# A change to a kernel

A Trainium2 kernel in Tile for eight cores. Each change is traced through the code before it is run; then its result is given, and at the end why.

## The inputs

From the reference program:

~~~python
kernel_name = 'mk_recurrent_d1_jaxref_r8_e7a584'
_drawn_inputs = setup_float32
def setup_float32(seed: int=0):
    np.random.seed(seed)
    _w = jnp.asarray
    def _L0_attn_setup():
        import jax, jax.numpy as jnp
        import numpy as np
        DIM = 512
        N_HEADS = 32
        HEAD_DIM = DIM // N_HEADS
        key = jax.random.key(0)
        k0, k1, k2, k3, k4 = jax.random.split(key, 5)
        B, T = (2, 256)
        x = jax.random.normal(k0, (B, T, DIM), dtype=jnp.float32)
        s = 1.0 / np.sqrt(DIM)
        wq = jax.random.normal(k1, (DIM, DIM), dtype=jnp.float32) * s
        wk = jax.random.normal(k2, (DIM, HEAD_DIM), dtype=jnp.float32) * s
        wv = jax.random.normal(k3, (DIM, HEAD_DIM), dtype=jnp.float32) * s
        wo = jax.random.normal(k4, (DIM, DIM), dtype=jnp.float32) * s
        return {'x': x, 'wq': wq, 'wk': wk, 'wv': wv, 'wo': wo}
    _L0_attn_in = _L0_attn_setup()
    def _L0_ffn_setup():
        import jax, jax.numpy as jnp
        import numpy as np
        THRESHOLD = 3.0
        def _ste_quant_rows(a):
            scale = jnp.max(jnp.abs(a), axis=-1, keepdims=True) / 127.0
            scale = jnp.maximum(scale, 1e-08)
            q = jnp.clip(jnp.round(a / scale), -127.0, 127.0) * scale
            return a + jax.lax.stop_gradient(q - a)
        def _linear8bit(x, W, b):
            col_max = jnp.max(jnp.abs(x), axis=tuple(range(x.ndim - 1)))
            outlier = col_max > THRESHOLD
            x_in = jnp.where(outlier, 0.0, x)
            x_out = jnp.where(outlier, x, 0.0)
            y = _ste_quant_rows(x_in) @ _ste_quant_rows(W).T
            y = y + x_out @ W.T + b
            return y
        key = jax.random.key(0)
        k1, k2, k3, k4, k5 = jax.random.split(key, 5)
        dim1, dim2 = (512, 2048)
        x = jax.random.normal(k1, (4, 256, dim1), dtype=jnp.float32)
        W1 = jax.random.normal(k2, (dim2, dim1), dtype=jnp.float32) * 0.02
        b1 = jax.random.normal(k3, (dim2,), dtype=jnp.float32) * 0.01
        W2 = jax.random.normal(k4, (dim1, dim2), dtype=jnp.float32) * 0.02
        b2 = jax.random.normal(k5, (dim1,), dtype=jnp.float32) * 0.01
        return {'x': x, 'W1': W1, 'b1': b1, 'W2': W2, 'b2': b2}
    _L0_ffn_in = _L0_ffn_setup()
    _d = {'L0_attn_x': _L0_attn_in['x'], 'L0_attn_wq': _L0_attn_in['wq'], 'L0_attn_wk': _L0_attn_in['wk'], 'L0_attn_wv': _L0_attn_in['wv'], 'L0_attn_wo': _L0_attn_in['wo'], 'L0_ffn_W1': _L0_ffn_in['W1'], 'L0_ffn_b1': _L0_ffn_in['b1'], 'L0_ffn_W2': _L0_ffn_in['W2'], 'L0_ffn_b2': _L0_ffn_in['b2']}
    _x0 = _d['L0_attn_x']
    _d['L0_attn_x'] = jax.random.normal(jax.random.fold_in(jax.random.key(0), 1), (4, 512, 512), dtype=_x0.dtype)
    del _x0
    return _d
def setup_float32(seed=0):
    import zlib
    import numpy as np
    out = dict(_drawn_inputs(seed))
    spreads = {}
    factors = {'L0_ffn_b1': 64.0, 'L0_ffn_b2': 62.185}
    for name, (base, spread) in spreads.items():
        noise = np.random.default_rng([zlib.crc32(name.encode()), seed]).standard_normal(out[name].shape)
        drawn = base * np.exp(spread * noise) if base else spread * noise
        out[name] = jnp.asarray(drawn.astype(out[name].dtype))
    for name, factor in factors.items():
        out[name] = (out[name] * factor).astype(out[name].dtype)
    return out
def setup_inputs():
    return {k: jnp.asarray(v).astype(jnp.bfloat16) for k, v in setup_float32(0).items()}
~~~

## The kernel

This version passes the check below.

~~~python
from concourse import mybir
import concourse.bass as bass
from concourse.libnrt import ArmIdentity
from concourse.replica_groups import get_cc_xor_peer_info
ACT = mybir.ActivationFunctionType
OP = mybir.AluOpType
AX = mybir.AxisListType
BF = mybir.dt.bfloat16
F32 = mybir.dt.float32
I16 = mybir.dt.int16
MAGIC = 12582912.0
G8 = [list(range(8))]
def input_shard_spec():
    return {
        "L0_attn_x": (("core_a", "core_b"), None, None),
        "L0_ffn_W1": (("core_a", "core_b", "hbm"), None),
        "L0_ffn_W2": (("core_a", "core_b", "hbm"), None),
    }
def arrivals(arm):
    return sum(get_cc_xor_peer_info(arm.logical + r, r, node_id_4=arm.node_id_4).peer_dma_mask.bit_count()
               for r in range(1, 8))
def kernel(tc, ins, outs):
    nc = tc.nc
    x_d = ins["L0_attn_x"][:, :, :]
    wq_d = ins["L0_attn_wq"][:, :]
    wk_d = ins["L0_attn_wk"][:, :]
    wv_d = ins["L0_attn_wv"][:, :]
    wo_d = ins["L0_attn_wo"][:, :]
    w1_d = ins["L0_ffn_W1"][:, :]
    b1_d = ins["L0_ffn_b1"]
    w2_d = ins["L0_ffn_W2"][:, :]
    b2_d = ins["L0_ffn_b2"]
    out_d = outs[0][:, :, :]
    pid = nc.partition_id()
    par = pid % 2
    E = mybir.EngineType
    with (
        tc.sbuf_pool(name="const", bufs=1) as cp,
        tc.sbuf_pool(name="work", bufs=1) as wp,
        tc.sbuf_pool(name="attn", bufs=2) as ap,
        tc.sbuf_pool(name="prob", bufs=8) as pp,
        tc.psum_pool(name="psS", bufs=2) as psS,
        tc.psum_pool(name="psO", bufs=1) as psO,
        tc.psum_pool(name="psM", bufs=2) as psM,
    ):
        xsrc = x_d.rearrange("o (h j s) c -> (o j) h s c", h=2, s=2)
        xt = wp.tile([128, 2, 2, 512], BF, name="xt")
        for h in range(2):
            nc.sync.dma_start(out=xt[:, h], in_=xsrc[:, h])
        w1 = wp.tile([128, 2, 512], BF, name="w1")
        nc.sync.dma_start(out=w1[:], in_=w1_d.rearrange("(t p) c -> p t c", p=128))
        wq = wp.tile([128, 4, 512], BF, name="wq")
        nc.sync.dma_start(out=wq[:], in_=wq_d.rearrange("(t p) d -> p t d", p=128))
        wkv = wp.tile([128, 4, 2, 16], BF, name="wkv")
        nc.sync.dma_start(out=wkv[:, :, 0], in_=wk_d.rearrange("(t p) d -> p t d", p=128))
        nc.sync.dma_start(out=wkv[:, :, 1], in_=wv_d.rearrange("(t p) d -> p t d", p=128))
        w2 = wp.tile([128, 1024], BF, name="w2")
        nc.sync.dma_start(out=w2[:], in_=w2_d.rearrange("o (h i) -> (o h) i", h=2))
        b1n = cp.tile([16, 128], BF, name="b1n")
        wo = wp.tile([128, 4, 512], BF, name="wo")
        b2bc = cp.tile([128, 512], BF, name="b2bc")
        cm1 = wp.tile([128, 4], F32, name="cm1")
        cm1a = wp.tile([128, 8, 4], F32, name="cm1a")
        cm2 = wp.tile([128, 16], F32, name="cm2")
        cm2a = wp.tile([128, 8, 16], F32, name="cm2a")
        w1s = [wp.tile([128, 4, 128], BF, name=f"w1s{i}") for i in range(2)]
        w1a = [wp.tile([128, 8, 4, 128], BF, name=f"w1a{i}") for i in range(2)]
        w2s = wp.tile([128, 64, 16], BF, name="w2s")
        w2a = wp.tile([128, 8, 64, 16], BF, name="w2a")
        oa = [wp.tile([128, 8, 512], BF, name=f"oa{i}") for i in range(2)]
        shared = [cm1a[:], cm2a[:], w1a[0][:], w1a[1][:], w2a[:], oa[0][:], oa[1][:]]
        with (
            tc.collective(replica_groups=G8, shared_outs=shared, sems=8) as cc,
            tc.manual_schedule(engines={E.PE, E.DVE, E.Activation, E.Pool}),
        ):
            def gather(i, dst, src, pat):
                inc = cc.remote_dma_broadcast_einops(dst, src, remote_sem=cc.sems[i], repeat=pat)
                cc.wait_inc(cc.sems[i], inc, acquire=[dst])
            eps = cp.tile([128, 1], F32, name="eps")
            nc.vector.memset(eps[:], 1e-5)
            one1 = cp.tile([1, 1], F32, name="one1")
            nc.vector.memset(one1[:], 1.0)
            mhalf = cp.tile([128, 2], F32, name="mhalf")
            nc.vector.memset(mhalf[:], -0.5)
            zz = cp.tile([128, 512], BF, name="zz")
            nc.gpsimd.memset(zz[:].bitcast(F32), 0.0)
            pwarm = psS.tile([128, 512], F32, name="pwarm", tag="s")
            def keep_warm(n):
                for _ in range(n):
                    nc.tensor.matmul(pwarm[:], lhsT=zz[:, 0:128], rhs=zz[:], start=True, stop=True)
            nc.sync.dma_start(out=b1n[:], in_=b1_d.rearrange("(i p) -> i p", p=128))
            nc.sync.dma_start(out=wo[:], in_=wo_d.rearrange("(t p) d -> p t d", p=128))
            nc.sync.dma_start(out=b2bc[:], in_=b2_d[None, :].to_broadcast([128, 512]))
            warm = cp.tile([128, 1], F32, name="warm")
            nc.scalar.activation(warm[:], eps[:], ACT.Sqrt)
            idf = cp.tile([128, 128], F32, name="idf")
            nc.gpsimd.memset(idf[:], 0.0)
            nc.gpsimd.affine_select(out=idf[:], in_=idf[:], compare_op=OP.not_equal, fill=1.0, base=0,
                                    pattern=[[-1, 128]], channel_multiplier=1)
            wkp = wp.tile([128, 4, 4, 32], BF, name="wkp")
            nc.vector.memset(wkp[:], 0.0)
            vz = wp.tile([128, 4, 48], BF, name="vz")
            nc.vector.memset(vz[:], 0.0)
            idb = cp.tile([128, 128], BF, name="idb")
            nidb = cp.tile([128, 128], BF, name="nidb")
            nc.vector.tensor_copy(idb[:], idf[:])
            nc.vector.tensor_scalar(out=nidb[:], in0=idf[:], scalar1=-1.0, scalar2=None, op0=OP.mult)
            mk2 = cp.tile([128, 2, 64], BF, name="mk2")
            nc.gpsimd.memset(mk2[:], 1.0)
            for par_v in range(2):
                nc.gpsimd.affine_select(out=mk2[0:64, par_v], in_=mk2[0:64, par_v], compare_op=OP.is_ge, fill=0.0,
                                        base=0, pattern=[[1, 64]], channel_multiplier=-1)
                nc.gpsimd.affine_select(out=mk2[64:128, par_v], in_=mk2[64:128, par_v], compare_op=OP.is_ge, fill=0.0,
                                        base=par_v - 1, pattern=[[1, 64]], channel_multiplier=-1)
            mk = cp.tile([128, 64], BF, name="mk")
            oz = cp.tile([128, 64], BF, name="oz")
            nc.gpsimd.memset(oz[:], 0.0)
            nc.gpsimd.memset(oz[:, 31:32], 1.0)
            oz0 = cp.tile([128, 32], BF, name="oz0")
            nc.gpsimd.memset(oz0[:], 1.0)
            nc.gpsimd.memset(oz0[:, 1:8], 0.0)
            wqp = wp.tile([128, 4, 8, 4, 32], BF, name="wqp")
            nc.gpsimd.memset(wqp[:].bitcast(F32), 0.0)
            sel = cp.tile([128, 4, 4, 2, 16], BF, name="sel")
            r16 = cp.tile([128, 1], F32, name="r16")
            nc.gpsimd.memset(r16[:], 0.0)
            for i in range(4):
                nc.gpsimd.affine_select(out=r16[:], in_=r16[:], compare_op=OP.not_equal, fill=1.0, base=-16 - 32 * i,
                                        pattern=[[0, 1]], channel_multiplier=1)
            xn = wp.tile([128, 2, 2, 512], BF, name="xn")
            xT = wp.tile([128, 4, 4, 2, 64], BF, name="xT")
            def own(ct):
                return xT[:, ct, :, 0, :]
            tps = {}
            def tokens(s, h):
                return xt[:, h, bass.ds(par if s == 0 else 1 - par, 1), :].rearrange("p s c -> p (s c)")
            def stats(s, h, mv):
                st = wp.tile([128, 6], F32, name=f"st{s}{h}")
                nc.vector.bn_stats(out=st[:], in_=tokens(s, h))
                nc.vector.bn_aggr(out=mv, in_=st[:])
            def transposes(s, h):
                tp = psM.tile([128, 4, 128], BF, name="tp", tag="m")
                tps[s, h] = tp
                for ct in range(4):
                    nc.tensor.transpose(tp[:, ct], xn[:, s, h, ct * 128:(ct + 1) * 128], idb[:])
            def untranspose(s, h):
                nc.scalar.copy(xT[:, :, 2 * h:2 * h + 2, s, :], tps[s, h][:].rearrange("p c (b j) -> p c b j", b=2))
            def row_scale(mx, n, tag):
                sc = wp.tile([n, mx.shape[1]], F32, name=f"sc{tag}")
                iv = wp.tile([n, mx.shape[1]], F32, name=f"iv{tag}")
                nc.vector.tensor_scalar(out=sc[:], in0=mx, scalar1=1.0 / 127.0, scalar2=1e-8, op0=OP.mult, op1=OP.max)
                nc.vector.reciprocal(iv[:], sc[:])
                return sc, iv
            def quant(eng, dst, src, sc, iv, tag, width):
                y = wp.tile([128, width], F32, name=f"y{tag}", tag=f"y{width}")
                eng.tensor_scalar(out=y[:], in0=src, scalar1=iv, scalar2=MAGIC, op0=OP.mult, op1=OP.add)
                eng.tensor_scalar(out=dst, in0=y[:], scalar1=-MAGIC, scalar2=sc, op0=OP.add, op1=OP.mult)
            w1T = wp.tile([128, 2, 4, 128], BF, name="w1T")
            mxw1 = [wp.tile([128, 1], F32, name=f"mxw1{t}") for t in range(2)]
            mv0 = [wp.tile([128, 2], F32, name=f"mv0{h}") for h in range(2)]
            rs0 = [wp.tile([128, 1], F32, name=f"rs0{h}") for h in range(2)]
            q1 = wp.tile([128, 2, 512], BF, name="q1")
            yw1 = wp.tile([128, 2, 512], F32, name="yw1", tag="y4")
            kT = wp.tile([128, 4, 128], BF, name="kT")
            qT = wp.tile([128, 8, 256], BF, name="qT")
            def w1_max(t):
                nc.vector.tensor_reduce(out=mxw1[t][:], in_=w1[:, t], op=OP.max, axis=AX.X, apply_absolute_value=True)
            def normalise(h):
                nc.vector.reciprocal(rs0[h][:], rs0[h][:])
                nc.vector.tensor_scalar(out=xn[:, 0, h], in0=tokens(0, h), scalar1=mv0[h][:, 0:1], scalar2=rs0[h][:],
                                        op0=OP.subtract, op1=OP.mult)
            def w1_transposes(t):
                tp = psO.tile([128, 4, 128], BF, name="tpw", tag="od"[t])
                for ct in range(4):
                    nc.tensor.transpose(tp[:, ct], w1[:, t, ct * 128:(ct + 1) * 128], idb[:])
                return tp
            def w1_delta(t):
                pd = [psO.tile([128, 2, 128], F32, name="pd", tag=tag) for tag in "od"]
                for ct in range(4):
                    c = slice(ct * 128, (ct + 1) * 128)
                    o = pd[ct // 2][:, ct % 2]
                    nc.tensor.matmul(o, lhsT=q1[:, t, c], rhs=idb[:], start=True, stop=False)
                    nc.tensor.matmul(o, lhsT=w1[:, t, c], rhs=nidb[:], start=False, stop=True)
                return pd
            def w1_mix(t, pd):
                dw = wp.tile([128, 2, 128], BF, name=f"dw{t}")
                for ct in range(2):
                    nc.scalar.mul(dw[:, ct], pd[1][:, ct], non1[:, 2 + ct:3 + ct])
                    nc.vector.scalar_tensor_tensor(out=w1s[t][:, ct], in0=pd[0][:, ct], scalar=non1[:, ct:ct + 1],
                                                   in1=w1T[:, t, ct], op0=OP.mult, op1=OP.add)
                return dw
            def round1(eng, dst, src, iv):
                eng.tensor_scalar(out=dst, in0=src, scalar1=iv, scalar2=MAGIC, op0=OP.mult, op1=OP.add)
            def round2(eng, dst, src, sc):
                eng.tensor_scalar(out=dst, in0=src, scalar1=-MAGIC, scalar2=sc, op0=OP.add, op1=OP.mult)
            def q_weights(ct, e):
                src = wq[:, ct].rearrange("p (n e d) -> p n e d", e=2, d=16)[:, :, e]
                (nc.scalar.copy if e else nc.gpsimd.tensor_copy)(
                    wqp[:, ct, 4 * e:4 * e + 4, :, 0:16].rearrange("p g i d -> p (g i) d"), src)
            pqs = {}
            def q_group(g2):
                if g2 == 0:
                    pqs[0] = pqs[1] = psS.tile([128, 2, 2, 256], F32, name="pq", tag="s")
                elif g2 > 1:
                    pqs[g2] = psM.tile([128, 2, 256], F32, name="pq", tag="m")
                for k in range(2):
                    for ct in range(4):
                        o = pqs[g2][:, k] if g2 > 1 else pqs[g2][:, k, g2]
                        nc.tensor.matmul(o, lhsT=wqp[:, ct, 4 * k + g2].rearrange("p i d -> p (i d)"),
                                         rhs=own(ct), start=ct == 0, stop=ct == 3)
            def q_copy(n):
                d = qT[:].rearrange("p (k g) t -> p k g t", k=2)
                nc.scalar.copy(d[:, :, n] if n > 1 else d[:, :, 0:2], pqs[n][:])
            keep_warm(6)
            for h in range(2):
                stats(0, h, mv0[h][:])
                nc.scalar.activation(rs0[h][:], mv0[h][:, 1:2], ACT.Sqrt, bias=eps[:])
            nc.scalar.activation(warm[:], eps[:], ACT.Exp)
            for h in range(2):
                normalise(h)
                transposes(0, h)
                keep_warm(2)
            tpw = [w1_transposes(0)]
            tpw.append(w1_transposes(1))
            cmh = wp.tile([128, 2, 4], F32, name="cmh")
            nc.vector.tensor_reduce(out=cmh[:, 0], in_=tps[0, 0][:], op=OP.max, axis=AX.X, apply_absolute_value=True)
            untranspose(0, 0)
            nc.vector.tensor_reduce(out=cmh[:, 1], in_=tps[0, 1][:], op=OP.max, axis=AX.X, apply_absolute_value=True)
            untranspose(0, 1)
            nc.vector.tensor_tensor(cm1[:], cmh[:, 0], cmh[:, 1], op=OP.max)
            for ct in range(4):
                q_weights(ct, 0)
            gather(0, cm1a[:], cm1[:], "R p f -> S p R f")
            w1_max(0)
            scw10, ivw10 = row_scale(mxw1[0][:], 128, "w10")
            mv1 = wp.tile([128, 2, 2], F32, name="mv1")
            rs1 = wp.tile([128, 2], F32, name="rs1")
            nm1 = wp.tile([128, 2], F32, name="nm1")
            for h in range(2):
                stats(1, h, mv1[:, h])
            nc.vector.tensor_scalar(out=rs1[:], in0=mv1[:, :, 1], scalar1=1e-5, scalar2=None, op0=OP.add)
            round1(nc.gpsimd, yw1[:, 0], w1[:, 0], ivw10[:])
            round2(nc.gpsimd, q1[:, 0], yw1[:, 0], scw10[:])
            nc.gpsimd.tensor_tensor(rs1[:], rs1[:], mhalf[:], op=OP.pow)
            nc.scalar.copy(w1T[:, 0], tpw[0][:])
            for ct in range(4):
                q_weights(ct, 1)
            b1T = wp.tile([128, 16], F32, name="b1T")
            pb1 = psS.tile([128, 16], BF, name="pb1", tag="s")
            nc.tensor.transpose(pb1[:], b1n[:], idb[0:16, 0:16])
            nc.scalar.copy(b1T[:], pb1[:])
            pqn = psS.tile([128, 2, 512], F32, name="pqn", tag="s")
            for t in range(2):
                for ct in range(4):
                    for b in range(2):
                        nc.tensor.matmul(pqn[64 * b:64 * b + 64, t], lhsT=own(ct)[:, 2 * t + b], rhs=wq[:, ct],
                                         start=ct == 0, stop=ct == 3, tile_position=(0, 64 * b))
            n2 = wp.tile([128, 2, 4], F32, name="n2")
            for t in range(2):
                qs = ap.tile([128, 512], F32, name="qs", tag="y")
                nc.scalar.activation(qs[:], pqn[:, t], ACT.Square, accum_out=n2[:, 0, t:t + 1])
            nc.scalar.copy(w1T[:, 1], tpw[1][:])
            q_group(0)
            pd1 = [w1_delta(0)]
            q_group(1)
            def masks(cma, n, tag):
                cg = wp.tile([128, n], F32, name=f"cg{tag}")
                non = wp.tile([128, n], F32, name=f"non{tag}")
                keep = wp.tile([128, n], I16, name=f"keep{tag}")
                nc.vector.tensor_reduce(out=cg[:], in_=cma[:].rearrange("p r f -> p f r"), op=OP.max, axis=AX.X)
                nc.vector.tensor_scalar(out=non[:], in0=cg[:], scalar1=3.0, scalar2=None, op0=OP.is_le)
                nc.vector.tensor_scalar(out=keep[:], in0=cg[:], scalar1=3.0, scalar2=32767.0, op0=OP.is_le, op1=OP.mult)
                return cg, non, keep
            def tokens_max(m, tag):
                tp = psM.tile([128, 2, 128], BF, name="tp", tag="m")
                mx = wp.tile([128, 2], F32, name=f"mx{tag}")
                for t in range(2):
                    nc.tensor.transpose(tp[:, t], m[:, t * 128:(t + 1) * 128], idb[:])
                return tp, mx
            _, non1, keep1 = masks(cm1a, 4, "1")
            nc.vector.scalar_tensor_tensor(out=nm1[:], in0=mv1[:, :, 0], scalar=-1.0, in1=rs1[:], op0=OP.mult, op1=OP.mult)
            nc.scalar.activation(xn[:, 1, 0], tokens(1, 0), ACT.Identity, scale=rs1[:, 0:1], bias=nm1[:, 0:1])
            nc.gpsimd.tensor_scalar(out=xn[:, 1, 1], in0=tokens(1, 1), scalar1=rs1[:, 1:2], scalar2=nm1[:, 1:2],
                                    op0=OP.mult, op1=OP.add)
            for ct in range(4):
                nc.gpsimd.tensor_copy(wkp[:, ct, :, 0:16], wkv[:, ct, 0].unsqueeze(1).to_broadcast([128, 4, 16]))
            transposes(1, 0)
            untranspose(1, 0)
            transposes(1, 1)
            untranspose(1, 1)
            m1 = wp.tile([128, 4, 256], BF, name="m1")
            for ct in range(4):
                nc.vector.tensor_scalar(out=m1[:, ct].rearrange("p (a b) -> p a b", a=4).bitcast(I16),
                                        in0=own(ct).bitcast(I16), scalar1=keep1[:, ct:ct + 1],
                                        scalar2=None, op0=OP.bitwise_and)
            for k in (2, 1):
                nc.vector.tensor_tensor(m1[:, 0:k], m1[:, 0:k], m1[:, k:2 * k], op=OP.max)
            tpx, mxx = tokens_max(m1[:, 0], "x")
            dw = w1_mix(0, pd1[0])
            nc.vector.tensor_reduce(out=mxx[:], in_=tpx[:], op=OP.max, axis=AX.X)
            sc1, iv1 = row_scale(mxx[:], 128, "x")
            nc.vector.tensor_tensor(w1s[0][:, 2:4], dw[:], w1T[:, 0, 2:4], op=OP.add)
            gather(1, w1a[0][:], w1s[0][:], "R p a b -> S p R a b")
            qx = wp.tile([128, 2, 512], BF, name="qx")
            yx = [wp.tile([128, 512], F32, name=f"yx{h}") for h in range(2)]
            xq = wp.tile([128, 4, 256], BF, name="xq")
            for h in range(2):
                round1(nc.vector, yx[h][:], xn[:, 0, h], iv1[:, h:h + 1])
            for h in range(2):
                round2(nc.vector, qx[:, h], yx[h][:], sc1[:, h:h + 1])
            pk = psM.tile([128, 512], F32, name="pk", tag="m")
            for ct in range(4):
                nc.tensor.matmul(pk[:], lhsT=wkp[:, ct].rearrange("p i d -> p (i d)"),
                                 rhs=xT[:, ct].rearrange("p b s j -> p (b s j)"), start=ct == 0, stop=ct == 3)
            nc.scalar.activation(kT[:].rearrange("p b k -> p (b k)"), pk[:], ACT.Identity, bias=r16[:])
            pv = psM.tile([128, 4, 2, 16], F32, name="pv", tag="m")
            for kb in range(4):
                for ct in range(4):
                    nc.tensor.matmul(pv[:, kb].rearrange("p a d -> p (a d)"), lhsT=xT[:, ct, kb].rearrange("p s j -> p (s j)"),
                                     rhs=wkv[:, ct].rearrange("p a d -> p (a d)"), start=ct == 0, stop=ct == 3)
            nc.scalar.copy(vz[:, :, 16:32], pv[:, :, 1])
            ks = wp.tile([128, 4, 16], F32, name="ks")
            nc.scalar.activation(ks[:], pv[:, :, 0], ACT.Square)
            q_copy(0)
            nc.vector.tensor_copy(n2[:, 0, 2:4], n2[:, 0, 0:2])
            nc.vector.tensor_reduce(out=n2[:, 1], in_=ks[:], op=OP.add, axis=AX.X)
            nm = wp.tile([128, 2], F32, name="nm")
            nc.vector.tensor_reduce(out=nm[:], in_=n2[:], op=OP.max, axis=AX.X)
            w1_max(1)
            scw11, ivw11 = row_scale(mxw1[1][:], 128, "w11")
            round1(nc.gpsimd, yw1[:, 1], w1[:, 1], ivw11[:])
            round2(nc.gpsimd, q1[:, 1], yw1[:, 1], scw11[:])
            pdx = [psM.tile([128, 2, 256], F32, name="pdx0", tag="m"), psO.tile([128, 2, 256], F32, name="pdx1", tag="o")]
            for h in range(2):
                for ct in range(4):
                    c = slice(ct * 128, (ct + 1) * 128)
                    o = pdx[ct // 2][:, ct % 2, h * 128:(h + 1) * 128]
                    nc.tensor.matmul(o, lhsT=qx[:, h, c], rhs=idb[:], start=True, stop=False)
                    nc.tensor.matmul(o, lhsT=xn[:, 0, h, c], rhs=nidb[:], start=False, stop=True)
            q_group(2)
            pn = psO.tile([1, 2, 128], F32, name="pn", tag="d")
            for k in range(2):
                nc.tensor.transpose(pn[:, k], nm[:, k:k + 1], idf[:])
            q_group(3)
            dx = wp.tile([128, 2, 256], BF, name="dx")
            for ct in range(2):
                nc.scalar.mul(dx[:, ct], pdx[1][:, ct], non1[:, 2 + ct:3 + ct])
                nc.vector.scalar_tensor_tensor(out=xq[:, ct].rearrange("p (a b) -> p a b", a=4),
                                               in0=pdx[0][:, ct].rearrange("p (a b) -> p a b", a=4),
                                               scalar=non1[:, ct:ct + 1], in1=own(ct), op0=OP.mult, op1=OP.add)
            nc.vector.tensor_tensor(xq[:, 2:4].rearrange("p c (a b) -> p c a b", a=4),
                                    dx[:].rearrange("p c (a b) -> p c a b", a=4), xT[:, 2:4, :, 0, :], op=OP.add)
            big = wp.tile([1, 2], F32, name="big")
            nc.vector.tensor_reduce(out=big[:], in_=pn[:], op=OP.max, axis=AX.X)
            nc.vector.tensor_tensor(big[:, 0:1], big[:, 0:1], big[:, 1:2], op=OP.mult)
            safe = wp.tile([1, 1], mybir.dt.int32, name="safe")
            nc.vector.tensor_scalar(out=safe[:], in0=big[:, 0:1], scalar1=16.0 * 60.0 ** 2, scalar2=None, op0=OP.is_le)
            q_copy(2)
            q_copy(3)
            pd1.append(w1_delta(1))
            dw = w1_mix(1, pd1[1])
            nc.vector.tensor_tensor(w1s[1][:, 2:4], dw[:], w1T[:, 1, 2:4], op=OP.add)
            nc.vector.tensor_copy(mk[:], mk2[:, bass.ds(par, 1), :].rearrange("p s q -> p (s q)"))
            def shift():
                am = wp.tile([128, 2, 4, 2, 64], F32, name="am", tag="m2")
                am1 = wp.tile([128, 2, 2, 4, 64], BF, name="am1", tag="y4")
                nc.gpsimd.memset(am[:], 0.0)
                nc.gpsimd.memset(am1[:], 0.0)
                for t in range(2):
                    nc.gpsimd.affine_select(out=am[:, t, :, 0], in_=am[:, t, :, 0], compare_op=OP.is_ge, fill=-1e38,
                                            base=128 * t, pattern=[[-64, 4], [-1, 64]], channel_multiplier=1)
                    for v in range(2):
                        nc.gpsimd.affine_select(out=am1[:, v, t], in_=am1[:, v, t], compare_op=OP.is_ge, fill=-1e38,
                                                base=128 * t + v - 1, pattern=[[-64, 4], [-1, 64]], channel_multiplier=1)
                    nc.vector.tensor_copy(am[:, t, :, 1], am1[:, bass.ds(par, 1), t].rearrange("p v b j -> p (v b) j"))
                sh = wp.tile([128, 2, 4, 32], BF, name="sh")
                nc.vector.memset(sh[:], 0.0)
                mr = wp.tile([128, 2, 4], F32, name="mr")
                for g in range(8):
                    for t in range(2):
                        for i in range(4):
                            r0 = 32 * i
                            sr = psS.tile([128, 512], F32, name="sr", tag="s")
                            nc.tensor.matmul(sr[:], lhsT=qT[r0:r0 + 17, g, 128 * t:128 * t + 128],
                                             rhs=kT[r0:r0 + 17].rearrange("p b k -> p (b k)"),
                                             start=True, stop=True, tile_position=(r0, 0))
                            sm = ap.tile([128, 512], F32, name="sm", tag="y")
                            nc.vector.tensor_tensor(sm[:], sr[:], am[:, t].rearrange("p b s j -> p (b s j)"), op=OP.add)
                            nc.vector.tensor_reduce(out=mr[:, t, i:i + 1], in_=sm[:], op=OP.max, axis=AX.X)
                    nc.vector.tensor_scalar(out=sh[:, :, :, 16], in0=mr[:], scalar1=-1.0, scalar2=None, op0=OP.mult)
                    st_ = psS.tile([128, 2, 128], BF, name="st_", tag="s")
                    for t in range(2):
                        nc.tensor.transpose(st_[:, t], sh[:, t].rearrange("p i d -> p (i d)"), idb[:])
                    nc.vector.tensor_tensor(qT[:, g], qT[:, g], st_[:].rearrange("p t q -> p (t q)"), op=OP.add)
            hT = wp.tile([128, 16, 256], BF, name="hT")
            phs = {}
            def ffn1(t, rp):
                ffn1_mm(t, rp)
                ffn1_out(t, rp)
            def ffn1_mm(t, rp):
                pool, tag = {2: (psO, "o"), 3: (psO, "d")}.get(t * 4 + rp, (psM, "m"))
                ph = phs[t, rp] = pool.tile([128, 2, 256], F32, name="ph", tag=tag)
                for k in range(2):
                    for ct in range(4):
                        nc.tensor.matmul(ph[:, k], lhsT=w1a[t][:, rp * 2 + k, ct], rhs=xq[:, ct], start=ct == 0, stop=ct == 3)
            def ffn1_out(t, rp):
                ph = phs[t, rp]
                i0 = rp * 4 + t
                for k in range(2):
                    i = i0 + 2 * k
                    if rp % 2:
                        nc.vector.tensor_scalar(out=hT[:, i], in0=ph[:, k], scalar1=b1T[:, i:i + 1], scalar2=None, op0=OP.add)
                    else:
                        nc.scalar.activation(hT[:, i], ph[:, k], ACT.Identity, bias=b1T[:, i:i + 1])
                nc.vector.tensor_reduce(out=cm2[:, i0:i0 + 3:2], in_=hT[:, i0:i0 + 3:2], op=OP.max, axis=AX.X,
                                        apply_absolute_value=True)
            nc.gpsimd.memset(sel[:], 0.0)
            for G in range(4):
                nc.gpsimd.affine_select(out=sel[:, G], in_=sel[:, G], compare_op=OP.not_equal, fill=1.0, base=-G,
                                        pattern=[[-32, 4], [-4, 2], [0, 16]], channel_multiplier=1)
            aT = wp.tile([128, 4, 256], BF, name="aT")
            first = ((0, 64), (0, 0, 0, 64))
            start = ((0, 128), (0, 128, 256, 384))
            nums, dens, probs = {}, {}, {}
            def score(half, G, e, u, kT, qT):
                es = (0, 1) if half == 0 else (e,)
                w = 192 if half == 0 else 448
                s_ = psS.tile([128, 2, 512], F32, name="s", tag="s")
                p = probs[half, G, e, u] = pp.tile([128, 2, len(es), w], BF, name="p", tag=f"p{half}")
                for n, e_ in enumerate(es):
                    for kb in range(len(first[half])):
                        f, c = first[half][kb], n * w + start[half][kb]
                        for v in range(2):
                            r0 = 32 * (2 * u + v)
                            nc.tensor.matmul(s_[:, v, c:c + 128 - f], lhsT=kT[r0:r0 + 17, kb],
                                             rhs=qT[r0:r0 + 17, e_ * 4 + G, 128 * half + f:128 * half + 128],
                                             start=True, stop=True, tile_position=(r0, 0))
                nc.scalar.activation(p[:].rearrange("p v e n -> p v (e n)"), s_[:, :, 0:len(es) * w], ACT.Exp, scale=0.25)
                eng = nc.vector if half == 0 and u else nc.gpsimd
                if half == 0:
                    d = p[:].rearrange("p v e (x q) -> p (v e) x q", q=64)[:, :, 0:3:2, :]
                    m = mk[:].unsqueeze(1).unsqueeze(1).to_broadcast([128, 4, 2, 64])
                else:
                    d = p[:, :, 0].rearrange("p v (x q) -> p v x q", q=64)[:, :, 4:7:2, :]
                    m = mk[:].unsqueeze(1).unsqueeze(1).to_broadcast([128, 2, 2, 64])
                eng.tensor_tensor(d, d, m, op=OP.mult)
            def values(half, G, es):
                if G == 0 and 0 in es:
                    nums[half] = psO.tile([128, 4, 128], F32, name="num", tag="o")
                    dens[half] = psO.tile([128, 128], F32, name="den", tag="d")
                num, den, nkb = nums[half], dens[half], len(first[half])
                for nd in range(2):
                    for e in es:
                        g = e * 4 + G
                        for kb in range(nkb):
                            f, c = first[half][kb], start[half][kb]
                            for i in range(4):
                                u, v = divmod(i, 2)
                                if half == 0:
                                    rhs = probs[0, G, 0, u][:, v, e, c:c + 128 - f]
                                else:
                                    rhs = probs[1, G, e, u][:, v, 0, c:c + 128 - f]
                                beg, end = G == 0 and e == 0 and kb == 0, G == 3 and e == 1 and kb == nkb - 1
                                if nd == 0:
                                    o, lhs = num[32 * i:32 * i + 32, G, f:128], vz[:, kb, 16 - 16 * e:48 - 16 * e]
                                else:
                                    o, lhs = den[32 * i:32 * i + 32, f:128], oz[:, 31 - g:63 - g] if g else oz0[:]
                                nc.tensor.matmul(o, lhsT=lhs, rhs=rhs, start=beg, stop=end, skip_group_check=True,
                                                 tile_position=(0, 32 * i))
            hd = {}
            def heads_copy(half):
                rd = ap.tile([128, 128], BF, name="rd", tag="rd")
                ns = ap.tile([128, 4, 128], F32, name="ns", tag="ns")
                nc.scalar.copy(ns[:], nums[half][:])
                ds = ap.tile([128, 128], F32, name="ds", tag="ds")
                nc.scalar.copy(ds[:], dens[half][:])
                hd[half] = ns, rd, ds
            def heads_recip(half):
                ns, rd, ds = hd[half]
                with nc.allow_low_precision("softmax weights are bf16"):
                    nc.vector.reciprocal(rd[:], ds[:])
            def heads(half):
                ns, rd, ds = hd[half]
                pb = psO.tile([128, 4, 128], F32, name="pb", tag="o")
                for G in range(4):
                    nc.tensor.matmul(pb[:, G], lhsT=sel[:, G].rearrange("p i e d -> p (i e d)"), rhs=rd[:],
                                     start=True, stop=True)
                nc.vector.tensor_tensor(aT[:, :, 128 * half:128 * half + 128], ns[:], pb[:], op=OP.mult)
            def sc0(G):
                for u in range(2):
                    score(0, G, 0, u, kT, qT)
            def sc1(G, e):
                for u in range(2):
                    score(1, G, e, u, kT, qT)
            def val(half, G):
                values(half, G, (0, 1))
            mxw2 = wp.tile([128, 1], F32, name="mxw2")
            q2 = wp.tile([128, 1024], BF, name="q2")
            w2T = wp.tile([128, 64, 16], BF, name="w2T")
            q2T = wp.tile([128, 64, 16], BF, name="q2T")
            mrow = wp.tile([1, 64], F32, name="mrow")
            mrow2 = wp.tile([1, 64, 2], F32, name="mrow2")
            w2x = {}
            def w2_max():
                nc.vector.tensor_reduce(out=mxw2[:], in_=w2[:], op=OP.max, axis=AX.X, apply_absolute_value=True)
            def w2_row():
                w2x["p"] = psO.tile([128, 2, 256], F32, name="prc", tag="d")
                pr = w2x["p"][0:1, 0, 0:128]
                nc.tensor.transpose(pr, mxw2[:], idf[:])
                nc.vector.tensor_reduce(out=mrow[:], in_=pr.rearrange("p (o h) -> p o h", h=2), op=OP.max, axis=AX.X)
                nc.vector.tensor_copy(mrow2[:], mrow[:].unsqueeze(2).to_broadcast([1, 64, 2]))
            def w2_quant():
                pc = w2x["p"][:, 1, 0:1]
                nc.tensor.matmul(pc, lhsT=mrow2[:].rearrange("p o h -> p (o h)"), rhs=one1[:], start=True, stop=True)
                sc, iv = row_scale(pc, 128, "w2")
                yw2 = wp.tile([128, 1024], F32, name="yw2", tag="y4")
                round1(nc.gpsimd, yw2[:], w2[:], iv[:])
                round2(nc.gpsimd, q2[:], yw2[:], sc[:])
            def w2_transposes(src, dst, f):
                tp = psS.tile([128, 8, 128], BF, name="tp", tag="s")
                for i in range(8):
                    nc.tensor.transpose(tp[:, i], src[:, i * 128:(i + 1) * 128], idb[:])
                nc.scalar.mul(dst[:].rearrange("p o (h i) -> p h i o", h=2), tp[:].rearrange("p i (o h) -> p h i o", h=2), f)
            w2_max()
            ffn1_mm(0, 0)
            safe_v = nc.values_load(safe[0:1, 0:1], engines=(E.PE, E.DVE, E.Pool), min_val=0, max_val=1)
            ffn1_out(0, 0)
            ffn1_mm(0, 1)
            with tc.If(safe_v == 0):
                shift()
            gather(2, w1a[1][:], w1s[1][:], "R p a b -> S p R a b")
            w2_row()
            ffn1_out(0, 1)
            sc0(0)
            ffn1_mm(0, 2)
            w2_quant()
            ffn1_out(0, 2)
            ffn1(0, 3)
            sc0(1)
            ffn1(1, 0)
            ffn1_mm(1, 1)
            sc0(2)
            ffn1_out(1, 1)
            w2_transposes(q2, q2T, 1.0)
            ffn1_mm(1, 2)
            sc0(3)
            ffn1_out(1, 2)
            ffn1(1, 3)
            gather(3, cm2a[:], cm2[:], "R p f -> S p R f")
            w2_transposes(w2, w2T, 2.0 ** -24)
            val(0, 0)
            val(0, 1)
            sc1(0, 0)
            val(0, 2)
            val(0, 3)
            heads_copy(0)
            heads_recip(0)
            sc1(0, 1)
            cg2, non2, keep2 = masks(cm2a, 16, "2")
            non2b = wp.tile([128, 16], BF, name="non2b")
            nc.vector.tensor_copy(non2b[:], non2[:])
            nc.vector.tensor_tensor(w2s[:], q2T[:], non2b[:].unsqueeze(1).to_broadcast([128, 64, 16]), op=OP.mult)
            nc.vector.tensor_tensor(w2s[:], w2s[:], w2T[:], op=OP.add)
            gather(4, w2a[:], w2s[:], "R p a b -> S p R a b")
            up2 = wp.tile([128, 16], F32, name="up2")
            nc.vector.tensor_scalar(out=up2[:], in0=non2[:], scalar1=1.0 - 2.0 ** 24, scalar2=2.0 ** 24, op0=OP.mult, op1=OP.add)
            hS = wp.tile([128, 16, 256], BF, name="hS")
            m2 = wp.tile([128, 16, 256], BF, name="m2", tag="m2")
            def h_masked(i):
                if i % 2:
                    nc.scalar.mul(hS[:, i], hT[:, i], up2[:, i:i + 1])
                else:
                    nc.gpsimd.tensor_scalar(out=hS[:, i], in0=hT[:, i], scalar1=up2[:, i:i + 1], scalar2=0.0,
                                            op0=OP.mult, op1=OP.add)
                nc.vector.tensor_scalar(out=m2[:, i].bitcast(I16), in0=hT[:, i].bitcast(I16), scalar1=keep2[:, i:i + 1],
                                        scalar2=None, op0=OP.bitwise_and)
            heads(0)
            for i in range(6):
                h_masked(i)
            sc1(1, 0)
            for i in range(6, 12):
                h_masked(i)
            sc1(1, 1)
            for i in range(12, 16):
                h_masked(i)
            val(1, 0)
            for k in (8, 4, 2, 1):
                nc.vector.tensor_tensor(m2[:, 0:k], m2[:, 0:k], m2[:, k:2 * k], op=OP.max)
            tph, mxh = tokens_max(m2[:, 0], "h")
            nc.vector.tensor_reduce(out=mxh[:], in_=tph[:], op=OP.max, axis=AX.X)
            sc2, iv2 = row_scale(mxh[:], 128, "h")
            bc = psM.tile([128, 256], F32, name="bc", tag="m")
            for t in range(2):
                nc.tensor.matmul(bc[:, t * 128:(t + 1) * 128], lhsT=iv2[:, t:t + 1].to_broadcast([128, 128]),
                                 rhs=idf[:], start=True, stop=True)
            hq = wp.tile([128, 2, 16, 128], BF, name="hq", tag="m2")
            py = []
            zh = {}
            def h_scale(n):
                t, i = zs[n]
                zh[n] = ap.tile([128, 4, 128], F32, name="zh", tag=f"zh{n % 2}")
                c = slice(t * 128, (t + 1) * 128)
                nc.vector.tensor_tensor(zh[n][:], hS[:, i:i + 4, c], bc[:, c].unsqueeze(1).to_broadcast([128, 4, 128]), op=OP.mult)
            def h_round(n):
                t, i = zs[n]
                y, o = zh[n][:].rearrange("p i j -> p (i j)"), hq[:, t, i:i + 4].rearrange("p i j -> p (i j)")
                if n in (1, 3, 5):
                    nc.gpsimd.tensor_scalar(out=y, in0=y, scalar1=1.0, scalar2=MAGIC, op0=OP.mult, op1=OP.add)
                    nc.gpsimd.tensor_scalar(out=o, in0=y, scalar1=-MAGIC, scalar2=1.0, op0=OP.add, op1=OP.mult)
                else:
                    nc.vector.tensor_scalar(out=o, in0=y, scalar1=MAGIC, scalar2=MAGIC, op0=OP.add, op1=OP.subtract)
            def ffn2(t, i, c=slice(0, 512)):
                for k in range(i, i + 4):
                    nc.tensor.matmul(py[t][:, c], lhsT=hq[:, t, k], rhs=w2a[:, c.start // 64:c.stop // 64, :, k],
                                     start=k == 0, stop=k == 15)
            zs = [(t, i) for t in range(2) for i in range(0, 16, 4)]
            od = out_d.rearrange("b (h j s) c -> j h b s c", h=2, s=2)
            rank = nc.sync.partition_id()
            us = {}
            pws = {}
            def gate(t, c):
                w = c.stop - c.start
                y = ap.tile([128, w], F32, name="y", tag="y")
                th = ap.tile([128, w], F32, name="th", tag="th")
                u = us[t, c.start] = ap.tile([128, w], BF, name="u", tag="u")
                nc.vector.scalar_tensor_tensor(out=y[:], in0=py[t][:, c], scalar=sc2[:, t:t + 1], in1=b2bc[:, c], op0=OP.mult, op1=OP.add)
                nc.scalar.activation(th[:], y[:], ACT.Tanh, scale=0.5)
                nc.vector.scalar_tensor_tensor(out=u[:], in0=th[:], scalar=1.0, in1=y[:], op0=OP.add, op1=OP.mult)
            def project(t):
                pws[t] = psS.tile([128, 512], F32, name="pw", tag="s")
                for G in range(4):
                    nc.tensor.matmul(pws[t][:], lhsT=aT[:, G, t * 128:(t + 1) * 128], rhs=wo[:, G], start=G == 0, stop=G == 3)
            def output(t, c, sem):
                u = us[t, c.start]
                nc.vector.scalar_tensor_tensor(out=u[:], in0=pws[t][:, c], scalar=0.5, in1=u[:], op0=OP.mult, op1=OP.mult)
                nc.vector.tensor_tensor(oa[t][:, 0, c], u[:], xt[:, t, bass.ds(par, 1), c].rearrange("p s c -> p (s c)"), op=OP.add)
                for arm in tc.SwitchCoreId([E.Pool], n=128):
                    r = arm.logical % 8
                    if r:
                        to = get_cc_xor_peer_info(arm.logical, r, node_id_4=arm.node_id_4)
                        cc.remote_dma(oa[t][:, r, c], oa[t][:, 0, c], remote_sem=cc.sems[sem], pid=to.peer_pid,
                                      routing_id=to.peer_routing_id, dma_engine_mask=to.peer_dma_mask)
                    else:
                        cc.wait_inc(cc.sems[sem], arrivals(arm), acquire=[oa[t][:, :, c]])
                with tc.If(rank == 0):
                    if c == full:
                        nc.sync.dma_start(out=od[:, t].rearrange("j b s c -> j b (s c)"),
                                          in_=oa[t][:].rearrange("j (b s) c -> j b (s c)", s=2))
                    else:
                        for p in range(2):
                            nc.sync.dma_start(out=od[:, t, :, p, c], in_=oa[t][:, p::2, c])
            def stay_warm(n):
                for _ in range(n):
                    nc.tensor.matmul(py[-1][:], lhsT=zz[:, 0:128], rhs=zz[:], start=True, stop=True)
            def z(n):
                if n < 7:
                    h_scale(n + 1)
                h_round(n)
            full, left, right = slice(0, 512), slice(0, 256), slice(256, 512)
            def out_bank(t):
                py.append(psM.tile([128, 512], F32, name=f"py{t}", tag="m"))
            h_scale(0)
            sc1(2, 0)
            out_bank(0)
            stay_warm(4)
            z(0)
            z(1)
            ffn2(*zs[0])
            sc1(2, 1)
            z(2)
            ffn2(*zs[1])
            val(1, 1)
            z(3)
            ffn2(*zs[2])
            z(4)
            sc1(3, 0)
            ffn2(*zs[3])
            out_bank(1)
            z(5)
            gate(0, full)
            sc1(3, 1)
            ffn2(*zs[4], left)
            val(1, 2)
            z(6)
            ffn2(*zs[5], left)
            project(0)
            z(7)
            ffn2(*zs[6], left)
            output(0, full, 5)
            val(1, 3)
            heads_copy(1)
            heads_recip(1)
            ffn2(*zs[7], left)
            heads(1)
            gate(1, left)
            project(1)
            for n in range(4, 8):
                ffn2(*zs[n], right)
            output(1, left, 6)
            gate(1, right)
            output(1, right, 7)
~~~

## The check

Each version is built for the chip and then run in the instruction-level simulator with its race detector on. The run must end, and the outputs must be finite and agree with the reference within bounds. A version can fail by a data race, a semaphore race, a deadlock, NaN or inf, wrong values, a read of memory that it has not written, or a refusal by the build. The simulator fills memory that was never written with NaN and refuses most reads of bytes that still belong to an earlier tile. Tile gives a tile its slot at its first write; tiles of one tag take their slots in the order in which the code first writes them, while other ready work may be reordered; a deadlock over slots is found when the kernel is built.

## Change 1, to the kernel above

~~~diff
--- before.py
+++ after.py
@@ -408,7 +408,7 @@
                 i0 = rp * 4 + t
                 for k in range(2):
                     i = i0 + 2 * k
-                    if rp % 2:
+                    if rp % 2 and (t, rp) != (1, 1):
                         nc.vector.tensor_scalar(out=hT[:, i], in0=ph[:, k], scalar1=b1T[:, i:i + 1], scalar2=None, op0=OP.add)
                     else:
                         nc.scalar.activation(hT[:, i], ph[:, k], ACT.Identity, bias=b1T[:, i:i + 1])
@@ -521,7 +521,6 @@
                 for i in range(8):
                     nc.tensor.transpose(tp[:, i], src[:, i * 128:(i + 1) * 128], idb[:])
                 nc.scalar.mul(dst[:].rearrange("p o (h i) -> p h i o", h=2), tp[:].rearrange("p i (o h) -> p h i o", h=2), f)
-            w2_max()
             ffn1_mm(0, 0)
             safe_v = nc.values_load(safe[0:1, 0:1], engines=(E.PE, E.DVE, E.Pool), min_val=0, max_val=1)
             ffn1_out(0, 0)
@@ -529,29 +528,27 @@
             with tc.If(safe_v == 0):
                 shift()
             gather(2, w1a[1][:], w1s[1][:], "R p a b -> S p R a b")
-            w2_row()
             ffn1_out(0, 1)
             sc0(0)
-            ffn1_mm(0, 2)
-            w2_quant()
-            ffn1_out(0, 2)
+            ffn1(0, 2)
+            w2_max()
             ffn1(0, 3)
             sc0(1)
             ffn1(1, 0)
-            ffn1_mm(1, 1)
+            w2_row()
+            ffn1(1, 1)
+            w2_quant()
             sc0(2)
-            ffn1_out(1, 1)
-            w2_transposes(q2, q2T, 1.0)
-            ffn1_mm(1, 2)
-            sc0(3)
-            ffn1_out(1, 2)
+            ffn1(1, 2)
             ffn1(1, 3)
             gather(3, cm2a[:], cm2[:], "R p f -> S p R f")
-            w2_transposes(w2, w2T, 2.0 ** -24)
+            sc0(3)
+            w2_transposes(q2, q2T, 1.0)
             val(0, 0)
             val(0, 1)
+            w2_transposes(w2, w2T, 2.0 ** -24)
+            val(0, 2)
             sc1(0, 0)
-            val(0, 2)
             val(0, 3)
             heads_copy(0)
             heads_recip(0)
@@ -567,14 +564,13 @@
             hS = wp.tile([128, 16, 256], BF, name="hS")
             m2 = wp.tile([128, 16, 256], BF, name="m2", tag="m2")
             def h_masked(i):
-                if i % 2:
+                if i % 4 == 1:
                     nc.scalar.mul(hS[:, i], hT[:, i], up2[:, i:i + 1])
                 else:
                     nc.gpsimd.tensor_scalar(out=hS[:, i], in0=hT[:, i], scalar1=up2[:, i:i + 1], scalar2=0.0,
                                             op0=OP.mult, op1=OP.add)
                 nc.vector.tensor_scalar(out=m2[:, i].bitcast(I16), in0=hT[:, i].bitcast(I16), scalar1=keep2[:, i:i + 1],
                                         scalar2=None, op0=OP.bitwise_and)
-            heads(0)
             for i in range(6):
                 h_masked(i)
             sc1(1, 0)
@@ -583,7 +579,12 @@
             sc1(1, 1)
             for i in range(12, 16):
                 h_masked(i)
+            heads(0)
             val(1, 0)
+            sc1(2, 0)
+            jw = psM.tile([128, 512], F32, name="jw", tag="m")
+            for _ in range(4):
+                nc.tensor.matmul(jw[:], lhsT=zz[:, 0:128], rhs=zz[:], start=True, stop=True)
             for k in (8, 4, 2, 1):
                 nc.vector.tensor_tensor(m2[:, 0:k], m2[:, 0:k], m2[:, k:2 * k], op=OP.max)
             tph, mxh = tokens_max(m2[:, 0], "h")
@@ -604,11 +605,7 @@
             def h_round(n):
                 t, i = zs[n]
                 y, o = zh[n][:].rearrange("p i j -> p (i j)"), hq[:, t, i:i + 4].rearrange("p i j -> p (i j)")
-                if n in (1, 3, 5):
-                    nc.gpsimd.tensor_scalar(out=y, in0=y, scalar1=1.0, scalar2=MAGIC, op0=OP.mult, op1=OP.add)
-                    nc.gpsimd.tensor_scalar(out=o, in0=y, scalar1=-MAGIC, scalar2=1.0, op0=OP.add, op1=OP.mult)
-                else:
-                    nc.vector.tensor_scalar(out=o, in0=y, scalar1=MAGIC, scalar2=MAGIC, op0=OP.add, op1=OP.subtract)
+                nc.vector.tensor_scalar(out=o, in0=y, scalar1=MAGIC, scalar2=MAGIC, op0=OP.add, op1=OP.subtract)
             def ffn2(t, i, c=slice(0, 512)):
                 for k in range(i, i + 4):
                     nc.tensor.matmul(py[t][:, c], lhsT=hq[:, t, k], rhs=w2a[:, c.start // 64:c.stop // 64, :, k],
@@ -660,42 +657,43 @@
             def out_bank(t):
                 py.append(psM.tile([128, 512], F32, name=f"py{t}", tag="m"))
             h_scale(0)
-            sc1(2, 0)
+            sc1(2, 1)
             out_bank(0)
             stay_warm(4)
             z(0)
+            ffn2(*zs[0])
             z(1)
-            ffn2(*zs[0])
-            sc1(2, 1)
+            sc1(3, 0)
+            ffn2(*zs[1])
             z(2)
-            ffn2(*zs[1])
+            ffn2(*zs[2])
+            z(3)
+            sc1(3, 1)
+            ffn2(*zs[3])
+            z(4)
+            gate(0, full)
             val(1, 1)
-            z(3)
-            ffn2(*zs[2])
-            z(4)
-            sc1(3, 0)
-            ffn2(*zs[3])
             out_bank(1)
+            ffn2(*zs[4], left)
             z(5)
-            gate(0, full)
-            sc1(3, 1)
-            ffn2(*zs[4], left)
+            project(0)
+            ffn2(*zs[5], left)
+            z(6)
             val(1, 2)
-            z(6)
-            ffn2(*zs[5], left)
-            project(0)
+            ffn2(*zs[6], left)
             z(7)
-            ffn2(*zs[6], left)
             output(0, full, 5)
             val(1, 3)
             heads_copy(1)
             heads_recip(1)
             ffn2(*zs[7], left)
+            gate(1, left)
             heads(1)
-            gate(1, left)
+            ffn2(*zs[4], right)
+            ffn2(*zs[5], right)
             project(1)
-            for n in range(4, 8):
-                ffn2(*zs[n], right)
+            ffn2(*zs[6], right)
+            ffn2(*zs[7], right)
             output(1, left, 6)
             gate(1, right)
             output(1, right, 7)
~~~

### Trace

Step 1. The hunks, in order.
- `ffn1_out`: for (1, 1) the bias add moves from VectorE to ScalarE; it touches `ph`, `b1T`, `hT[:, 5]` and `hT[:, 7]`.
- `w2_max`, `w2_row` and `w2_quant` move later; they touch `mxw2`, `prc` (psO tag "d"), `mrow`, `mrow2`, `yw2` (tag "y4") and `q2`.
- The split `ffn1_mm`/`ffn1_out` calls join into `ffn1`; `sc0(2)`, `sc0(3)`, both `w2_transposes`, `val(0, 2)` and `sc1(0, 0)` change places (psS tag "s", prob tags "p0" and "p1").
- `h_masked`: odd `i` with `i % 4 == 3` goes to GpSimd. `heads(0)` moves below the masks.
- `sc1(2, 0)` moves up behind `val(1, 0)`; a new tile `jw` (psM tag "m") gets four matmuls.
- `h_round`: n = 1, 3, 5 move to VectorE in a single instruction.
- Tail: `sc1(2, 1)`, `sc1(3, 0)`, `sc1(3, 1)`, `val(1, 1)`, `val(1, 2)`, `project`, `heads(1)`, `gate(1, left)` and the right-half `ffn2` calls are interleaved anew.

Step 2. Is the new ScalarE arm in `ffn1_out` legal? `nc.scalar.activation(hT[:, i], ph[:, k], ACT.Identity, bias=b1T[:, i:i + 1])` already serves even `rp`. It reads PSUM and writes SBUF with a per-partition bias. For (1, 1), i0 = 5 and i takes 5 and 7, both inside 16 columns, and `cm2[:, 5:8:2]` is unchanged. Legal.

Step 3. Does tag "d" stay free of a circle? It has one slot. The order is now `pn`, `ph` of (0, 3), `prc`, `den` of half 0. `ph` is last read by the VectorE bias add in `ffn1(0, 3)`, which comes before `w2_row`. `prc` is last read by `row_scale(pc, 128, "w2")`, which comes before `val(0, 0)`. Every release precedes the next first write. `mxw2` is written by `w2_max` after `ffn1(0, 2)`, before `nc.tensor.transpose(pr, mxw2[:], idf[:])`. `yw2` still follows `yw1` and `am1` on "y4". `q2` is written in `w2_quant`, ahead of `w2_transposes(q2, q2T, 1.0)`. Closed.

Step 4. Half 0 of the probabilities: `sc0(0)` to `sc0(3)` make 4 × 2 = 8 tiles of tag "p0", and the pool has `bufs=8`, so none waits. `values` for G reads `probs[0, G, 0, u]` after `sc0(G)` in all four cases. `heads_copy(0)` stays behind `val(0, 3)`. Nothing is read before it is made.

Step 5. `h_masked` on GpSimd reads `hT` and `up2` and writes `hS`, all in SBUF, with the instruction already used for even `i`. `heads(0)` takes tag "o" for `pb` after `ns` has copied `num`; `val(1, 0)` then takes "o" for the new `num` after the VectorE multiply that reads `pb`, which is written earlier. The order holds.

Step 6. `jw` on tag "m": two slots. The order is `jw`, `tph`, `bc`, `py0`, `py1`. `jw` is only written, so its slot is released after its last matmul. `tph` ends at `mxh`. `bc` lives until `h_scale(7)`, called in `z(6)`. `py0` lives until `gate(0, full)`. `py1` is first written by `ffn2(*zs[4], left)`, behind `gate(0, full)`, so `py0`'s slot serves it. No circle here. `h_round` as one add and subtract on VectorE is the form already used for n = 0.

Step 7. Does tag "p1" keep enough slots? `score` allocates `pp.tile([128, 2, len(es), w], BF, name="p", tag=f"p{half}")`, one per (G, e, u), first written by the ScalarE Exp. The pool is `tc.sbuf_pool(name="prob", bufs=8)`. In the new order:
- tiles 1–2: `sc1(0, 0)`; 3–4: `sc1(0, 1)`; 5–6: `sc1(1, 0)`; 7–8: `sc1(1, 1)`. All eight slots are full.
- `val(1, 0)` reads tiles 1–4 and frees four slots.
- tiles 9–10: `sc1(2, 0)`, behind `val(1, 0)`; tiles 11–12: `sc1(2, 1)`. The four freed slots are used up, so all eight are full again.
- tiles 13–14: `sc1(3, 0)`, placed after `z(1)`. No slot is free until G = 1's tiles 5–8 have been read.

The readers of tiles 5–8 are the matmuls of `val(1, 1)`, through `probs[1, G, e, u][:, v, 0, c:c + 128 - f]` with G = 1. In the new text `val(1, 1)` stands after `sc1(3, 1)`, `ffn2(*zs[3])` and `gate(0, full)`. In the earlier text it stood before `sc1(3, 0)`.

Step 8. Is that only a delay? TensorE is in `tc.manual_schedule(engines={E.PE, E.DVE, E.Activation, E.Pool})`, whose name and use point to the written order on these queues. Its order there is:
- scores of `sc1(3, 0)` for u = 0 and u = 1, filling both slots of psS tag "s" (`bufs=2`);
- `ffn2(*zs[1])` and `ffn2(*zs[2])`;
- scores of `sc1(3, 1)` for u = 0, needing an "s" slot;
- `ffn2(*zs[3])`, then `val(1, 1)`.

An "s" slot comes free when the Exp of `sc1(3, 0)`, u = 0, has read `s_`. That Exp cannot be issued, since its output tile 13 has no slot. Tile 13 waits for `val(1, 1)`, which is queued on TensorE behind the scores of `sc1(3, 1)`. The circle is: Exp (3, 0, 0) waits for `val(1, 1)`; `val(1, 1)` is behind score (3, 1, 0); score (3, 1, 0) waits for Exp (3, 0, 0).

Step 9. Can anything break it? Psum "s" has no third slot, and 2 × 2 banks of psS, 2 of psO and 2 of psM already make the 8 banks that the Trainium skill's PSUM page gives per partition. ScalarE is in the same manual schedule, so in the written order the Exps of `sc1(3, 0)` also hold back the `Tanh` of `gate(0, full)`. Hoisting `val(1, 1)` over the scores would help. `val(1, 1)` itself is ready early, so a free scheduler could do it; the manual schedule over TensorE speaks against that.

Step 10. The rest, briefly. Later `val(1, 2)` and `val(1, 3)` follow their scores. `heads(1)` follows `heads_copy(1)`, and `gate(1, left)` follows `ffn2(*zs[7], left)`. `project(1)` follows `heads(1)`. `output` keeps semaphores 5, 6 and 7 in one use each. No further fault is found there.

Step 11. Weighing. The single finding is the slot circle between "p1" and "s" across ScalarE and TensorE. It does not depend on timing as long as the queues keep the written order, and a circle over slots is found when the kernel is built. The forecast is a deadlock at the point where `sc1(3, 0)` needs a thirteenth probability tile; the remaining doubt is whether the scheduler may move `val(1, 1)` forward.

Verdict before the run: it deadlocks (chance of passing: 7 in 100).

### Result

The version deadlocked.

~~~text
concourse.bass_interp.DeadlockException: Deadlock detected!
Tile p_1612 (needed by I-1621, InstActivation from kernel.py::438) is waiting for a slot of tag 'p1' of pool 'prob' (bufs=8); all of that tag's slots are held by p_1383, p_1395, p_1419, p_1431, p_1523, p_1535, p_1573, p_1585.
Tile s_1649 (needed by I-1651, InstMatmult from kernel.py::435) is waiting for a slot of tag 's' (without tag= or offset=, a tile's tag is its name) of pool 'psS' (bufs=2); all of that tag's slots are held by s_1611, s_1623.
If the tiles on a line above must be live at the same time, raise bufs= for their tag or give some of them another tag.
Core 0, ins I-1622, InstTensorTensor from kernel.py::446 deadlocked waiting for instruction I-1621, InstActivation from kernel.py::438 to complete in instruction I-1622
Core 0, ins I-1633, InstActivation from kernel.py::438 deadlocked waiting for instruction I-1621, InstActivation from kernel.py::438 to start in instruction I-1633
Core 0, ins I-1634, InstTensorTensor from kernel.py::446 deadlocked waiting for instruction I-1633, InstActivation from kernel.py::438 to complete in instruction I-1634
Core 0, ins I-1634, InstTensorTensor from kernel.py::446 deadlocked waiting for instruction I-1622, InstTensorTensor from kernel.py::446 to start in instruction I-1634
Core 0, ins I-1652, InstMatmult from kernel.py::435 deadlocked waiting for instruction I-1651, InstMatmult from kernel.py::435 to start in instruction I-1652
Core 0, ins I-1653, InstMatmult from kernel.py::435 deadlocked waiting for instruction I-1652, InstMatmult from kernel.py::435 to start in instruction I-1653
Core 0, ins I-1654, InstMatmult from kernel.py::435 deadlocked waiting for instruc
~~~

## Trying a fix

Steps 7 and 8 found this: `p_1612`, wanted by the Exp I-1621, is tile 13 of "p1" with 8 slots; `s_1649`, wanted by matmul I-1651, is the `sc1(3, 1)` score. `val(1, 1)` must return to a place before `sc1(3, 0)`; the change's other moves can stay.

~~~diff
--- before.py
+++ after.py
@@ -664,4 +664,5 @@
             ffn2(*zs[0])
             z(1)
+            val(1, 1)
             sc1(3, 0)
             ffn2(*zs[1])
@@ -673,5 +674,4 @@
             z(4)
             gate(0, full)
-            val(1, 1)
             out_bank(1)
             ffn2(*zs[4], left)
~~~

`val(1, 1)` needs only the masked tiles 5 to 8, made before `h_scale(0)`, and the banks opened by `val(1, 0)`. It frees four slots, exactly enough for tiles 13 to 16, so no later reader gates an Exp. Tags "s", "o" and "d" release in written order, and on "m" `py0`'s slot serves `py1`. The accumulation still runs G = 0, 1, 2, 3. What remains is a race or value fault elsewhere in the large change that the deadlock hid; none was found, so a pass is likely. Chance of passing: 88 in 100.

The patched version passed the check.

The pass confirms that the slot circle is gone and shows no second fault; the patched version was not run on a chip. The patch cures the fault and gives up one reordering, `val(1, 1)` behind `gate(0, full)`. The other hunks passed together, none alone. The forecast says "needs only the masked tiles 5 to 8" and the banks; the matmuls also read `vz` and `oz`, both written earlier. The try also says that `val(1, 1)` "must return to a place before `sc1(3, 0)`", which is too strict. By the code, a place behind `sc1(3, 0)` but ahead of `sc1(3, 1)` breaks the circle too, because both scores of `sc1(3, 0)` have their "s" slots and TensorE then reaches `val(1, 1)` unblocked; that placement was not run.

## Why change 1 failed

The deciding rule comes from code and message: a slot returns only after its tile's last access, here a read, and `tc.manual_schedule` keeps TensorE's written order, so a reader queued behind a blocked matmul cannot free anything. Before the change, `val(1, 1)` stood ahead of `sc1(3, 0)`, so the slots of tiles 5 to 8 came free without waiting for any score of G = 3.

On a chip. The build stops while the instructions are being ordered, so no program exists and nothing reaches a chip.

The trace in hindsight. One list is incomplete: step 3 gives the order on tag "d" as `pn`, `ph` of (0, 3), `prc`, `den`, but `w1_delta(1)` also takes "d" for a `pd` tile between `pn` and that `ph`. Its last reader is in `w1_mix(1, pd1[1])`, written before `ffn1(0, 3)`, so the step's conclusion stands. Steps 7 and 8 decided it, and they hold. Recounted: 8 − 4 + 4 = 8 slots held before `sc1(3, 0)`; "p0" takes 4 × 2 = 8; PSUM takes 4 + 2 + 2 = 8 banks. In the patched version the count before `sc1(3, 0)` is 8 − 4 = 4, and tiles 13 to 16 bring it back to 8. Steps 8, 9 and 11 rested on the guess that `tc.manual_schedule` keeps TensorE's written order; the deadlock settles that doubt, and the pass of the patched version agrees with it.

To carry over. When a consumer such as `val(1, 1)` moves behind later producers in a manually scheduled kernel, count the live tiles of its tag at each new producer. Then see whether the freeing reader is queued behind an instruction that waits for that producer, whether for its data, through another tag or through another queue.
